# A change to a kernel

A Trainium2 kernel in raw Bass. Each change is traced through the code before it is run; then its result is given, and at the end why.

## The inputs

From the reference program:

~~~python
kernel_name = 'mk_conv_seq_d2_conv_nchw64_r4_cb755f'
~~~

The reference program's inputs, by name, type and shape:

~~~text
x: float32 [32, 16, 56, 56]
L0_conv_beta: float32 [16]
L1_conv_w_off: float32 [27, 16, 3, 3]
L1_conv_b_off: float32 [27]
L1_conv_w: float32 [16, 16, 3, 3]
L1_conv_b: float32 [16]
L1_conv_gamma: float32 [16]
L1_conv_beta: float32 [16]
~~~

## The kernel

This version passes the check below. Parts that the changes do not touch are left out, as marked.

~~~python
import concourse.bass as bass
from concourse import mybir
from contextlib import ExitStack
B, C, H, W = 32, 16, 56, 56
O = 16
KK = 9
HW = H * W
M_ALL = B * HW
GROUPS = 4
GB = B // GROUPS
PADW = W + 2
PADHW = (H + 2) * PADW
PAIRS = B // 2
UNIT_ROWS = 4
UNITS = H // UNIT_ROWS
N_UNITS = PAIRS * UNITS
UPX = UNIT_ROWS * W
WIN = 8
N_WIN = 15
BASE_WIN = 7
BASE_SHIFT = 4
STAGE_ROWS = UNIT_ROWS + 2 + WIN - 1
TOP = 64
NEAR = 2 * WIN
XT_ROWS = TOP + H + TOP
# ... lines 26 to 34 stand in the diff
Y_KINDS = 2 * WIN
VIEWS = H + 2
VIEW_ROWS = VIEWS + WIN - 1
STEPS = VIEWS // 2
SPAN = 19
LEFT = 6
RIGHT = 32 - LEFT
COLUMNS = tuple((first - LEFT, max(0, first - LEFT), min(W, first + RIGHT)) for first in range(0, W, SPAN))
GROUP = 5
G_SLOTS = 20
BLOCK = 8
BLOCKS = H // BLOCK
def program(nc, dr):
    fp32, f32r, i32 = mybir.dt.float32, mybir.dt.float32r, mybir.dt.int32
    ALU, ACT, AX = mybir.AluOpType, mybir.ActivationFunctionType, mybir.AxisListType
    def dram(name, offset, dims):
        return bass.AP(tensor=dr[name].tensor, offset=offset, ap=dims)
    def sub(tile, part, parts, offset, dims):
        pitch = tile[:].ap[0][0]
        return bass.AP(tensor=tile[:].tensor, offset=part * pitch + offset, ap=[[pitch, parts]] + dims)
    def peel(eng, count, body):
        body(0, False)
        with eng.Fori(1, count - 1) as it:
            body(it, False)
        body(count - 1, True)
# ... lines 60 to 63 left out
    with outer:
        def tools(stack):
            def sb(name, cols, dt=fp32, parts=128):
                return stack.enter_context(nc.sbuf_tensor(name, [parts, cols], dt))
            def ps(name, banks=1):
                return stack.enter_context(nc.psum_tensor(name, [128, 512 * banks], fp32))
            def sem(name):
                return stack.enter_context(nc.semaphore(name))
            return sb, ps, sem
        sb, ps, sem = tools(outer)
# ... lines 74 to 78 left out
        zeros = sb("zeros", XT_ROWS * C)
        image_tiles = ExitStack()
        sb, ps, sem = tools(image_tiles)
        X = sb("X", GROUPS * HW)
        XH = sb("XH", GROUPS * PADHW)
        with ExitStack() as st:
            sb, ps, sem = tools(st)
            CH = 448
            IT = GROUPS * HW // CH // 2
# ... lines 88 to 92 left out
            pix = [sb(f"pix{i}", 512, parts=112) for i in range(2)]
# ... lines 94 to 109 left out
            def _(sp):
                for g in range(GROUPS):
                    sp.dma_start(X[:, g * HW:(g + 1) * HW],
                                 dram("x", g * 128 * HW, [[HW, 128], [1, HW]])).then_inc(x_loaded[g], 16)
            @block.gpsimd
            def _(pool):
                pool.memset(XH[:, :], 0.0).then_inc(zeroed, 1)
                pool.memset(zeros[:, :], 0.0).then_inc(zeroed, 1)
                pool.wait_ge(zeroed, 2)
            @block.scalar
            def _(act):
                for tile, name in LOADS:
                    n = tile[:].shape[1]
                    act.dma_start(tile[:, :], dram(name, 0, [[n, 128], [1, n]])).then_inc(consts_loaded, 16)
# ... lines 124 to 139 left out
            def _(dve):
# ... lines 141 to 145 left out
                for g in range(GROUPS):
                    dve.wait_ge(x_loaded[g], 16)
                    last = nc.vector.reduce_sum(xs4[:, g:g + 1], X[:, g * HW:(g + 1) * HW], axis=AX.X)
# ... lines 149 to 152 left out
                for g in range(GROUPS):
                    v = X[:, g * HW:(g + 1) * HW]
# ... lines 155 to 233 left out
        with ExitStack() as st:
# ... lines 235 to 237 left out
            IT = H // ROWS
            xst = [sb(f"xst{i}", CH + W) for i in range(2)]
            xts = [sb(f"xts{i}", GB * ROWS * C, parts=W) for i in range(2)]
# ... lines 241 to 248 left out
            def _(pe):
                pe.wait_ge(padded, 2)
                def lead(c, g, yb):
                    wait(pe, with_beta, c - 1)
                    nc.tensor.matmul(ps_w[g % 2][:, 0:CH], wm[:, :], sub(X, 0, 128, g * HW + yb * CH, [[1, CH]]),
# ... lines 254 to 302 left out
            def _(sp):
                for first in (TOP - NEAR, TOP + H):
                    sp.dma_start(dram("xt", first * C, [[XT_ROW, W], [W * XT_ROW, B], [1, NEAR * C]]),
                                 sub(zeros, 0, W, 0, [[0, B], [1, NEAR * C]])).then_inc(stored_pads, 16)
                for row in (0, H + 1):
                    sp.dma_start(dram("xh", row * PADW, [[PADHW, 128], [128 * PADHW, GROUPS], [1, PADW]]),
                                 sub(XH, 0, 128, row * PADW, [[PADHW, GROUPS], [1, PADW]])).then_inc(stored_xh, 16)
                def body(yb, last):
                    for g in range(GROUPS):
                        sp.wait_ge(sorted_, yb * GROUPS + g + 1)
                        sp.dma_start(dram("xt", g * GB * W * XT_ROW + (TOP + yb * ROWS) * C,
# ... lines 314 to 316 left out
                        sp.dma_start(dram("xh", g * 128 * PADHW + (yb * ROWS + 1) * PADW, [[PADHW, 128], [1, ROWS * PADW]]),
# ... lines 318 to 325 left out
        with ExitStack() as st:
# ... lines 327 to 329 left out
            HALF = H // 2
            NCH = HALF // ROWS
# ... lines 332 to 334 left out
            x3 = [sb(f"x3{i}", H * PADW) for i in range(2)]
            om = [sb(f"om{i}", HALF * W) for i in range(2)]
# ... lines 337 to 342 left out
            def _(sp):
                sp.dma_start(woff[:, :], dram("woff", 0, [[3 * 2 * 32, 128], [1, 3 * 2 * 32]])).then_inc(w_loaded, 16)
                sp.dma_start(boff[:, :], dram("boff", 0, [[1, 128], [1, 1]])).then_inc(w_loaded, 16)
                def body(it, last):
                    for b in range(2):
                        pair = 2 * it + b
                        wait(sp, convolved, (pair - 1) * NCH)
                        for dy in range(3):
                            sp.dma_start(sub(x3[b], dy * 2 * C, 2 * C, 0, [[1, H * PADW]]),
                                         dram("xh", pair * 2 * C * PADHW + dy * PADW,
                                              [[PADHW, 2 * C], [1, H * PADW]])).then_inc(x3_loaded[b], 16)
# ... lines 354 to 359 left out
            def _(pe):
                pe.wait_ge(w_loaded, 32)
                pe.wait_ge(x3_padded, 2)
                def body(it, last):
                    for b in range(2):
                        pair = 2 * it + b
                        pe.wait_ge(x3_loaded[b], 48 * (it + 1))
                        for ch in range(NCH):
                            n = pair * NCH + ch
                            wait(pe, biased, n - 1)
                            for kx in range(3):
                                for j in range(4):
                                    i, h = j // 2, j % 2
                                    m = nc.tensor.matmul(ps_o[ch % 2][32 * j:32 * j + 32, 0:CH],
                                                         woff[:, (2 * kx + i) * 32:(2 * kx + i + 1) * 32],
                                                         sub(x3[b], 0, 128, (h * HALF + ch * ROWS) * PADW + kx,
# ... lines 376 to 380 left out
            def _(act):
                act.wait_ge(w_loaded, 32)
                def body(it, last):
                    for b in range(2):
                        pair = 2 * it + b
                        wait(act, om_stored[b], 64 * it)
                        for ch in range(NCH):
                            n = pair * NCH + ch
                            act.wait_ge(convolved, n + 1)
                            nc.scalar.activation(om[b][:, ch * CH:(ch + 1) * CH], ps_o[ch % 2][:, 0:CH],
                                                 ACT.Identity, bias=boff[:, 0:1]).then_inc(biased, 1)
                        act.wait_ge(biased, (pair + 1) * NCH)
                        for j in range(4):
                            i, h = j // 2, j % 2
                            act.dma_start(dram("om", (pair * 2 + i) * OM_IMG + h * HALF * W, [[HW, 32], [1, HALF * W]]),
                                          sub(om[b], 32 * j, 32, 0, [[1, HALF * W]])).then_inc(om_stored[b], 16)
                peel(act, PAIRS // 2, body)
                for b in range(2):
                    act.wait_ge(om_stored[b], 64 * PAIRS // 2)
        with ExitStack() as st:
            sb, ps, sem = tools(st)
            RPC = DCH // W
            HALF = DCH // 2
            oy = [sb(f"oy{i}", DCH) for i in range(2)]
            ox = [sb(f"ox{i}", DCH) for i in range(2)]
            logit = [sb(f"logit{i}", DCH) for i in range(2)]
            mask = [sb(f"mask{i}", DCH) for i in range(2)]
# ... lines 408 to 422 stand in the diff
                return sub(tile, 0, 128, 0, [[W, 2], [2 * W, RPC // 2], [1, W]])
            def sorted_rows(tile, first=0):
                return sub(tile, 0, 128, first * DCH, [[HALF, 2], [W, RPC // 2], [1, W]])
            @block.sync
# ... lines 427 to 453 stand in the diff
                    wait(act, low, n - 1)
                    nc.scalar.activation(sorted_rows(mask[b]), by_parity(logit[b]), ACT.Sigmoid).then_inc(masked, 1)
                    for r in range(WIN):
                        a = nc.scalar.activation(sorted_rows(tent_y[b], r), by_parity(oy[b]), ACT.Abs, bias=shift[:, r:r + 1])
                    a.then_inc(distant, 1)
                def back(n):
                    b = n % 2
                    act.wait_ge(scaled, n + 1)
                    wait(act, stored[b], 32 * (n // 2))
                    nc.scalar.copy(kinds(parts[b], 0, WIN), kinds(tent_y[b], 0, WIN)).then_inc(high, 1)
                def store(n):
# ... lines 465 to 490 stand in the diff
                        r = nc.vector.tensor_reduce(sub(ranges[k], 0, 128, n * RPC, [[1, RPC]]),
                                                    sub(tile, 0, 128, 0, [[W, RPC], [1, W]]), axis=AX.X, op=op)
                    r.then_inc(ranged, 1)
                    dve.wait_ge(distant, n + 1)
                    nc.vector.tensor_scalar(tent_y[b][:, :], tent_y[b][:, :], 1.0, 1.0,
                                            ALU.min, ALU.subtract).then_inc(capped, 1)
                    dve.wait_ge(capped, n + 1)
                    dve.wait_ge(masked, n + 1)
                    nc.vector.tensor_tensor(kinds(tent_y[b], 0, WIN), kinds(tent_y[b], 0, WIN),
                                            sub(mask[b], 0, 128, 0, [[0, WIN], [1, DCH]]), ALU.mult).then_inc(scaled, 1)
                    dve.wait_ge(high, n + 1)
                    nc.vector.tensor_tensor(kinds(parts[b], WIN, WIN), kinds(tent_y[b], 0, WIN),
                                            kinds(parts[b], 0, WIN).bitcast(fp32), ALU.subtract).then_inc(low, 1)
        with ExitStack() as st:
            sb, ps, sem = tools(st)
            ROW = TAPS_PX
            IMAGE = VIEW_ROWS * C
            sel32 = sb("sel32", 128)
            sel = sb("sel", 128, f32r)
            conv_w = sb("conv_w", KK * 32)
            conv_b = sb("conv_b", 1)
            at = sb("at", 1)
            stage = sb("stage", len(COLUMNS) * IMAGE)
            rows = [sb(f"rows{b}", KK * GROUP * W, f32r) for b in range(2)]
            place = [sb(f"place{b}", KK * GROUP * W) for b in range(2)]
# ... lines 516 to 526 left out
            rows_loaded = [sem(f"rows_loaded{b}") for b in range(2)]
            place_loaded = [sem(f"place_loaded{b}") for b in range(2)]
# ... lines 529 to 533 left out
            BATCHES = tuple((first, min(GROUP, STEPS - first)) for first in range(0, STEPS, GROUP))
            block = st.enter_context(nc.Block())
            def columns(v):
                first = 2 if v >= H + 1 else 1 if v >= H else 0
                end = 1 if v == 0 else 2 if v == 1 else 3
                return first * 3 * W, end * 3 * W
            def both(p):
                return columns(2 * p)[0], columns(2 * p + 1)[1]
            def two(tile, pitch, v, offset=0):
                lo, hi = columns(v)
                return sub(tile, 0, 128, offset + lo, [[pitch, 2], [1, hi - lo]])
            def taps(tile, part, parts, p, lo, hi):
                return sub(tile[p // GROUP % 2], part, parts, lo // W * GROUP * W + p % GROUP * W,
                           [[GROUP * W, (hi - lo) // W], [1, W]])
            def slot(v):
                return v % G_SLOTS * 2 * ROW
            def ahead(it, p, last):
                if p < STEPS:
                    return it, p
                return None if last else (it + 1, p - STEPS)
            def block_of(it, p):
                if p == BLOCK // 2:
                    return None
                at = (it, (p - BLOCK // 2 - 1) // (BLOCK // 2)) if p > BLOCK // 2 else (it - 1, BLOCKS - 1)
                if isinstance(at[0], int) and at[0] < 0:
                    return None
                return at + ((p - BLOCK // 2 - 1) % (BLOCK // 2) if p > BLOCK // 2 else p,)
            @block.sync
            def _(sp):
                def load_rows(pair, n):
                    first, count = BATCHES[n]
# ... lines 565 to 582 stand in the diff
                        for j, (x0, lo, hi) in enumerate(COLUMNS):
                            sp.dma_start(sub(stage, 32 * g + lo - x0, hi - lo, j * IMAGE + first * C, [[1, count * C]]),
                                         dram("xt", ((pair * 2 + g % 2) * W + lo) * XT_ROW + (TOP - 5 + first) * C,
                                              [[XT_ROW, hi - lo], [1, count * C]])).then_inc(stage_loaded[c], 16)
                def store(pair, n, blk):
                    sp.wait_ge(res_ready, n + 1)
                    for j in range(4):
                        i, h = j // 2, j % 2
                        sp.dma_start(dram("conv", (pair * 2 + i) * O * HW + (blk * BLOCK + h * UNIT_ROWS) * W,
                                          [[HW, O], [1, UPX]]), res[32 * j:32 * j + O, :]).then_inc(res_stored, 16)
                sp.wait_ge(cleared, 3)
                load_rows(0, 0)
                for c in range(len(BANDS)):
                    load_stage(0, c)
                def body(it, last):
                    for p in range(STEPS):
                        if p % GROUP == 0:
                            n = p // GROUP + 1
                            if n < len(BATCHES) or not last:
                                wait(sp, even_spread, STEPS * it + p)
                                load_rows(it + n // len(BATCHES), n % len(BATCHES))
                        for c, (first, count) in enumerate(BANDS):
                            if p == (min(first + count, VIEWS) - 1) // 2 and not last:
                                sp.wait_ge(sampled, STEPS * it + p + 1)
                                load_stage(it + 1, c)
                        if done := block_of(it, p):
                            if done[2] == BLOCK // 2 - 1:
                                store(done[0], BLOCKS * done[0] + done[1], done[1])
                peel(sp, PAIRS, body)
                store(PAIRS - 1, BLOCKS * PAIRS - 1, BLOCKS - 1)
                sp.wait_ge(res_stored, 64 * BLOCKS * PAIRS)
            @block.gpsimd
            def _(pool):
                for tile in (stage[:, :], rows[0][:, :].bitcast(fp32), rows[1][:, :].bitcast(fp32)):
                    pool.memset(tile, 0.0).then_inc(cleared, 1)
            @block.tensor
            def _(pe):
                pe.wait_ge(cast, 1)
                pe.wait_ge(consts_loaded, 16 * len(LOADS))
# ... lines 622 to 628 stand in the diff
                    lo, hi = columns(2 * p)
                    for i in range(2):
                        m = nc.tensor.matmul(ps_even_y[:, i * 512 + lo:i * 512 + hi], sel[32 * i:32 * i + 32, :],
                                             taps(rows, 32 * i, 32, p, lo, hi), start=True, stop=True)
                    m.then_inc(even_spread, 1)
                def spread_odd(it, p, i):
                    n = STEPS * it + p
                    wait(pe, odd_kept, 2 * n + i)
                    lo, hi = columns(2 * p + 1)
                    g = 2 + i
                    nc.tensor.matmul(ps_odd_y[:, lo:hi], sel[32 * g:32 * g + 32, :], taps(rows, 32 * g, 32, p, lo, hi),
                                     start=True, stop=True).then_inc(odd_spread, 1)
                def sample(it, p):
                    n = STEPS * it + p
                    for c, (first, count) in enumerate(BANDS):
                        if p == max(0, (first - WIN + 1) // 2):
                            pe.wait_ge(stage_loaded[c], 16 * 4 * len(COLUMNS) * (it + 1))
                    pe.wait_ge(tent_ready, n + 1)
                    wait(pe, even_kept, n)
                    wait(pe, odd_weighted, n)
                    for j, (x0, x_lo, x_hi) in enumerate(COLUMNS):
                        first, count = SPAN * j, min(SPAN, W - SPAN * j)
                        for g in range(4):
                            i, v = g % 2, 2 * p + g // 2
                            lo, hi = columns(v)
                            dims = [[W, (hi - lo) // W], [1, count]]
                            m = nc.tensor.matmul(sub(ps_v[g // 2], 0, 128, i * 512 + lo + first, dims),
                                                 stage[32 * g:32 * g + 32, j * IMAGE + v * C:j * IMAGE + (v + WIN) * C],
                                                 sub(tent_x[p % 3], 32 * g, 32, lo + first, dims), start=True, stop=True)
                    m.then_inc(sampled, 1)
                def reduce(it, blk, t):
# ... lines 660 to 662 left out
                    for k in range(2 * t, KK if t == BLOCK // 2 - 1 else 2 * t + 2):
                        ky = k // 3
                        for piece in range(2):
                            for j in range(4):
                                i, h = j // 2, j % 2
                                v = BLOCK * blk + UNIT_ROWS * h + ky
                                whole = min(UNIT_ROWS, G_SLOTS - v % G_SLOTS)
                                first, count = ((0, whole), (whole, UNIT_ROWS - whole))[piece]
                                if count:
                                    m = nc.tensor.matmul(
                                        ps_r[32 * j:32 * j + 32, first * W:(first + count) * W],
                                        conv_w[:, k * 32:(k + 1) * 32],
                                        sub(G, 0, 128, slot(v + first) + i * ROW + k * W, [[2 * ROW, count], [1, W]]),
                                        start=(k == 0), stop=(k == KK - 1), skip_group_check=True)
                        if k == KK - 1:
# ... lines 678 to 684 left out
                        sample(it, p)
                        spread_even(it, p)
                        if to:
                            rows_ready(*to)
                            spread_odd(*to, 0)
                        if at := block_of(it, p):
                            if at[2] == 0:
                                pe.wait_ge(even_weighted, STEPS * at[0] + BLOCK // 2 * (at[1] + 1) + 1)
                            reduce(*at)
                        if to:
                            spread_odd(*to, 1)
                peel(pe, PAIRS, body)
                pe.wait_ge(even_weighted, STEPS * PAIRS)
                for t in range(BLOCK // 2):
                    reduce(PAIRS - 1, BLOCKS - 1, t)
            @block.scalar
            def _(act):
                for tile, name in LOADS:
                    n = tile[:].shape[1]
                    act.dma_start(tile[:, :], dram(name, 0, [[n, 128], [1, n]])).then_inc(consts_loaded, 16)
                act.wait_ge(consts_loaded, 16 * len(LOADS))
                nc.scalar.copy(sel[:, :], sel32[:, :]).then_inc(cast, 1)
                def distance(it, p):
# ... lines 708 to 714 stand in the diff
                                         taps(place, 0, 128, p, lo, hi), ACT.Abs, bias=at[:, 0:1]).then_inc(distant, 1)
                def keep_odd(it, p, i):
                    n = STEPS * it + p
                    act.wait_ge(odd_spread, 2 * n + i + 1)
                    if i == 0:
                        wait(act, odd_weighted, n - 1)
                    lo, hi = columns(2 * p + 1)
                    nc.scalar.copy(odd_y[p % 3][:, i * ROW + lo:i * ROW + hi], ps_odd_y[:, lo:hi]).then_inc(odd_kept, 1)
                def keep_even(it, p):
                    n = STEPS * it + p
                    act.wait_ge(sampled, n + 1)
                    wait(act, even_weighted, n - 1)
                    nc.scalar.copy(two(even_v[p % 3], ROW, 2 * p), two(ps_v[0], 512, 2 * p)).then_inc(even_kept, 1)
                def result(n):
                    act.wait_ge(reduced, n + 1)
                    wait(act, res_stored, 64 * n)
                    nc.scalar.activation(res[:, :], ps_r[:, 0:UPX], ACT.Identity, bias=conv_b[:, 0:1]).then_inc(res_ready, 1)
                distance(0, 0)
                keep_odd(0, 0, 0)
                distance(0, 1)
                keep_odd(0, 0, 1)
                def body(it, last):
                    for p in range(STEPS):
# ... lines 738 to 790 left out
        with ExitStack() as st:
# ... lines 792 to 796 left out
            ranges = sb("ranges", len(RANGES) * 2 * KK * H, parts=PAIRS)
            unit_range = sb("unit_range", len(RANGES) * UNITS, parts=PAIRS)
            wide = sb("wide", 2 * UNITS, parts=PAIRS)
            bounds = sb("bounds", 2 * N_WIN, parts=PAIRS)
            need = sb("need", 2 * PU, parts=PAIRS)
            flags = sb("flags", FLAGS + 2, parts=PAIRS)
            tables = sb("tables", 2 * TABLE, parts=1)
            needed, ordinal = (tables[0:1, k * TABLE:(k + 1) * TABLE] for k in range(2))
            all_flags = sb("all_flags", PAIRS * FLAGS, parts=1)
            turn_of = sb("turn_of", TABLE, i32, parts=1)
            any_unit = sb("any_unit", N_UNITS, i32, parts=1)
            any_pair = sb("any_pair", PAIRS, i32, parts=1)
            outside_at = sb("outside_at", N_WIN, i32, parts=1)
            outside_at32 = sb("outside_at32", N_WIN, parts=1)
            far_any = sb("far_any", 1, parts=1)
            any_far = sb("any_far", 1, i32, parts=1)
            xsel = sb("xsel", 5 * 128, parts=64)
            xwin_bias = sb("xwin_bias", N_WIN)
            xconv_w = sb("xconv_w", KK * 32)
            xstage = [sb(f"xstage{i}", STAGE_ROWS * C) for i in range(2)]
            xrows = sb("xrows", KK * UPX, parts=64)
# ... lines 818 to 821 left out
            before, added_to = sb("before", UPX // 2), sb("added_to", UPX // 2)
# ... lines 823 to 830 left out
            def windows(eng, work):
                eng.wait_ge(S["x_tables"], 5)
                with eng.Fori(0, PAIRS) as pair:
                    some = eng.value_load(any_pair[0:1, bass.ds(pair, 1)], min_val=0, max_val=1)
                    with eng.If(some > 0):
                        with eng.Fori(0, UNITS) as u:
                            some_u = eng.value_load(any_unit[0:1, bass.ds(pair * UNITS + u, 1)], min_val=0, max_val=1)
                            with eng.If(some_u > 0):
                                with eng.Fori(0, N_WIN) as win:
                                    turn = eng.value_load(turn_of[0:1, bass.ds((pair * UNITS + u) * N_WIN + win, 1)],
                                                          min_val=0, max_val=TABLE)
                                    with eng.If(turn > 0):
                                        work(turn, pair, u, win)
# ... lines 844 to 846 left out
            def conv_quarters(tile, pair, u):
                for j in range(4):
                    i, h = j // 2, j % 2
                    yield (dram("conv", (pair * 2 + i) * O * HW + u * UPX + h * (UPX // 2), [[HW, O], [1, UPX // 2]]),
                           sub(tile, 32 * j, O, 0, [[1, UPX // 2]]))
            @block.sync
            def _(sp):
                for k, name in enumerate(RANGES):
                    n = 2 * KK * H
                    sp.dma_start(sub(ranges, 0, PAIRS, k * n, [[1, n]]), dram(name, 0, [[n, PAIRS], [1, n]])).then_inc(S["x_ranges"], 16)
                sp.dma_start(bounds[:, :], dram("bounds", 0, [[2 * N_WIN, PAIRS], [1, 2 * N_WIN]])).then_inc(S["x_ranges"], 16)
                sp.wait_ge(S["x_step"], 15)
                sp.dma_start(dram("needed", 0, [[PU, PAIRS], [1, PU]]), need[:, PU:]).then_inc(S["x_need_stored"], 16)
                sp.dma_start(dram("needed", TABLE, [[FLAGS, PAIRS], [1, FLAGS]]), flags[:, 0:FLAGS]).then_inc(S["x_need_stored"], 16)
                sp.wait_ge(S["x_need_stored"], 32)
                sp.dma_start(all_flags[:, :], dram("needed", TABLE, [[PAIRS * FLAGS, 1], [1, PAIRS * FLAGS]])
                             ).then_inc(S["x_need_loaded"], 16)
                sp.dma_start(needed, dram("needed", 0, [[TABLE, 1], [1, TABLE]])).then_inc(S["x_need_loaded"], 16)
# ... lines 865 to 867 left out
                with sp.If(far > 0):
                    for a, z in ((0, TOP - NEAR), (TOP + H + NEAR, XT_ROWS)):
                        sp.dma_start(dram("xt", a * C, [[XT_ROW, W], [W * XT_ROW, B], [1, (z - a) * C]]),
                                     sub(zeros, 0, W, 0, [[0, B], [1, (z - a) * C]])).then_inc(S["x_pads"], 16)
                    sp.wait_ge(S["x_pads"], 32)
                sp.nop()
                def work(turn, pair, u, win):
                    for i in range(2):
                        sp.dma_start(sub(xstage[i], 64 * i, W, 0, [[1, STAGE_ROWS * C]]),
                                     dram("xt", (pair * 2 + i) * W * XT_ROW + (TOP - 1 - 60 + u * UNIT_ROWS + win * WIN) * C,
                                          [[XT_ROW, W], [1, STAGE_ROWS * C]])).then_inc(S["x_loaded"], 16)
                    for part, kind in ((0, 1), (2, 0), (32, 2)):
                        sp.dma_start(sub(xrows, part, 2, 0, [[UPX, KK], [1, UPX]]),
                                     dram("om", pair * 2 * OM_IMG + kind * KK * HW + u * UPX,
                                          [[OM_IMG, 2], [HW, KK], [1, UPX]])).then_inc(S["x_loaded"], 16)
                    for there, here in conv_quarters(before, pair, u):
                        sp.dma_start(here, there).then_inc(S["x_before"], 16)
                    sp.wait_ge(S["x_added"], turn)
                    sp.sem_inc(S["x_turn"], 1)
                    for there, here in conv_quarters(added_to, pair, u):
                        sp.dma_start(there, here).then_inc(S["x_stored"], 16)
# ... lines 889 to 896 left out
            def _(dve):
# ... lines 898 to 903 left out
                n = 2 * KK * H
                for k, op in enumerate((ALU.max, ALU.min, ALU.max, ALU.min)):
                    step(nc.vector.tensor_reduce(unit_range[:, k * UNITS:(k + 1) * UNITS],
                                                 sub(ranges, 0, PAIRS, k * n, [[UNIT_ROWS, UNITS], [H, 2 * KK], [1, UNIT_ROWS]]),
                                                 axis=AX.XY, op=op))
                for k, op, bound in ((0, ALU.is_gt, float(RIGHT - SPAN - 1)), (1, ALU.is_lt, float(1 - LEFT))):
# ... lines 910 to 921 left out
                for k, first in enumerate((0, BASE_WIN + 2)):
                    step(nc.vector.tensor_reduce(flags[:, FLAGS + k:FLAGS + k + 1],
                                                 sub(need, 0, PAIRS, PU + first, [[N_WIN, UNITS], [1, BASE_WIN - 1]]),
# ... lines 925 to 938 left out
                def work(turn, pair, u, win):
# ... lines 940 to 963 left out
            def _(act):
                for tile, name in ((xsel, "xsel"), (xwin_bias, "win_bias"), (xconv_w, "conv_w"), (outside, "outside"),
                                   (outside_at32, "outside_at")):
                    parts, n = tile[:].shape
                    act.dma_start(tile[:, :], dram(name, 0, [[n, parts], [1, n]])).then_inc(S["x_consts"], 16)
                act.wait_ge(S["x_cleared"], 5)
                act.dma_start(xrows[4:6, :], dram("xfixed", 0, [[KK * UPX, 2], [1, KK * UPX]])).then_inc(S["x_fixed"], 16)
                act.wait_ge(S["x_consts"], 80)
                def work(turn, pair, u, win):
# ... lines 973 to 982 left out
            def _(pe):
# ... lines 984 to 986 left out
                taps = lambda q: sub(xrows, 0, 64, q * W, [[UPX, KK], [1, W]])
                def work(turn, pair, u, win):
                    pe.wait_ge(S["x_loaded"], 80 * turn)
                    pe.wait_ge(S["x_masked"], turn)
                    for q in range(UNIT_ROWS):
# ... lines 992 to 1000 left out
                        for i in range(2):
                            for ky in range(3):
                                m = nc.tensor.matmul(xps_v[:, i * 512 + ky * 3 * W:i * 512 + (ky + 1) * 3 * W],
                                                     xstage[i][:, (q + ky) * C:(q + ky + WIN) * C],
                                                     xtent[:, ky * 3 * W:(ky + 1) * 3 * W], start=True, stop=True)
                        m.then_inc(Q["x_sampled"][q], 1)
                    pe.wait_ge(Q["x_weighted"][UNIT_ROWS - 1], turn)
                    for k in range(KK):
                        for j in range(4):
                            i, h = j // 2, j % 2
                            m = nc.tensor.matmul(xps_r[32 * j:32 * j + 32, 0:UPX // 2], xconv_w[:, k * 32:(k + 1) * 32],
                                                 sub(xG, 0, 128, (i * UNIT_ROWS + 2 * h) * ROW + k * W, [[ROW, 2], [1, W]]),
                                                 start=(k == 0), stop=(k == KK - 1))
                    m.then_inc(S["x_reduced"], 1)
                windows(pe, work)
        with ExitStack() as st:
            sb, ps, sem = tools(st)
            CH = 448
            NCH = GROUPS * HW // CH
            PER = HW // CH
# ... lines 1021 to 1023 left out
            X = sb("conv_out", GROUPS * HW)
            XH = sb("image", GROUPS * PADHW)
            y = [sb(f"y{i}", HW) for i in range(2)]
            ps_s = [ps("ps_mean"), ps("ps_var")]
            loaded = [sem(f"conv_loaded{g}") for g in range(GROUPS)]
# ... lines 1029 to 1034 left out
            def _(sp):
                for g in range(GROUPS):
                    sp.dma_start(X[:, g * HW:(g + 1) * HW],
                                 dram("conv", g * 128 * HW, [[HW, 128], [1, HW]])).then_inc(loaded[g], 16)
                for g in range(GROUPS):
                    sp.dma_start(XH[:, g * PADHW:(g + 1) * PADHW],
                                 dram("xh", g * 128 * PADHW, [[PADHW, 128], [1, PADHW]])).then_inc(image_loaded[g], 16)
                for g in range(GROUPS):
                    sp.wait_ge(added, g + 1)
                    sp.dma_start(dram("out", g * 128 * HW, [[HW, 128], [1, HW]]), y[g % 2][:, :]).then_inc(out_stored[g % 2], 16)
# ... lines 1045 to 1053 left out
            def _(act):
# ... lines 1055 to 1057 left out
                for g in range(GROUPS):
                    wait(act, out_stored[g % 2], 16 * (g // 2))
                    nc.scalar.activation(y[g % 2][:, :], X[:, g * HW:(g + 1) * HW], ACT.Relu, scale=t[:, 8:9],
                                         bias=t[:, 10:11]).then_inc(activated, 1)
            @block.vector
            def _(dve):
# ... lines 1064 to 1068 left out
                for c in range(NCH):
                    if c % PER == 0:
                        dve.wait_ge(loaded[c // PER], 16)
# ... lines 1072 to 1080 left out
                step(nc.vector.tensor_scalar(t[:, 3:4], ps_s[1][:, 0:1], 1.0 / GB, 1e-5, ALU.mult, ALU.add))
                dve.wait_ge(act_step, 1)
                step(nc.vector.reciprocal(t[:, 5:6], t[:, 4:5]))
                step(nc.vector.scalar_tensor_tensor(t[:, 6:7], t[:, 5:6], t[:, 3:4], t[:, 4:5],
                                                    ALU.mult, ALU.add))
                step(nc.vector.reciprocal(t[:, 7:8], t[:, 6:7]))
                step(nc.vector.tensor_scalar(t[:, 8:9], t[:, 7:8], 2.0, vecs[:, 1:2], ALU.mult, ALU.mult))
                step(nc.vector.tensor_tensor(t[:, 9:10], t[:, 0:1], t[:, 8:9], ALU.mult))
                step(nc.vector.tensor_tensor(t[:, 10:11], vecs[:, 2:3], t[:, 9:10], ALU.subtract))
                for g in range(GROUPS):
                    dve.wait_ge(image_loaded[g], 16)
                    dve.wait_ge(activated, g + 1)
                    nc.vector.tensor_tensor(y[g % 2][:, :].rearrange("p (r w) -> p r w", w=W),
                                            y[g % 2][:, :].rearrange("p (r w) -> p r w", w=W),
                                            sub(XH, 0, 128, g * PADHW + PADW + 1, [[PADW, H], [1, W]]),
                                            ALU.add).then_inc(added, 1)
def shape_constants():
    import numpy as np
    f = np.float32
    p = np.arange(128)
    img, ch = p // C, p % C
    eye = np.eye(128, dtype=f)
    out = {"ident": eye, "same_image": (img[:, None] == img[None]).astype(f),
           "same_channel": (ch[:, None] == ch[None]).astype(f), "eps_eye": (1e-5 * eye).astype(f),
# ... lines 1105 to 1112 stand in the diff
    at = (np.arange(KK) % 3 - 1)[:, None] + np.arange(W)[None]
    xsel = np.zeros((64, 5, 128), f)
    for i in range(2):
        xsel[i, 0, 64 * i:64 * i + 64] = 1.0
        xsel[2 + i, 1 + i, :] = 1.0
        xsel[32 + i, 3 + i, :] = 1.0
    xsel[4, 0, :] = 1.0
    xsel[5, 0, :] = -(m % 64)
    out["xsel"] = xsel.reshape(64, 5 * 128)
    xfixed = np.ones((2, KK, UNIT_ROWS, W), f)
    xfixed[0] = at[:, None, :]
    out["xfixed"] = xfixed.reshape(2, KK * UPX)
    out["win_bias"] = -(WIN * np.arange(N_WIN)[None, :] - 60 + (p // C)[:, None]).astype(f)
    start = np.minimum(np.arange(W) // SPAN, len(COLUMNS) - 1) * SPAN
    off = p[:, None] % 64 - start[None]
    outside = np.ones((128, 2, KK, W), f)
    outside[:, 0] = ((off < -LEFT) | (off >= RIGHT))[:, None]
    out["outside"] = outside.reshape(128, 2 * TAPS_PX)
    out["outside_at"] = np.where(np.arange(N_WIN) == BASE_WIN, 0, TAPS_PX).astype(f).reshape(1, N_WIN)
    big = 3e38
    j = np.arange(N_WIN)
    start = WIN * j - 60
    hi = np.where(j > BASE_WIN, start - 1, big).astype(f)
    lo = np.where(j < BASE_WIN, start + WIN, -big).astype(f)
    out["bounds"] = np.broadcast_to(np.stack([hi, lo])[None], (PAIRS, 2, N_WIN)).copy().reshape(PAIRS, 2 * N_WIN)
    return out
def kernel(x, L0_conv_beta, L1_conv_w_off, L1_conv_b_off, L1_conv_w, L1_conv_b, L1_conv_gamma, L1_conv_beta):
    import numpy as np
    import concourse.bacc as bacc
    from concourse.bass_utils import run_bass_kernel_spmd
    f = np.float32
    arrays = shape_constants()
    arrays["x"] = np.ascontiguousarray(x)
    w_off, w = np.asarray(L1_conv_w_off), np.asarray(L1_conv_w)
    tile = lambda v: np.tile(np.asarray(v), GB)
    vecs = np.zeros((128, 4), f)
    for n, v in enumerate((L0_conv_beta, L1_conv_gamma, L1_conv_beta)):
        vecs[:, n] = tile(v)
    arrays["vecs"] = vecs
    woff = np.zeros((4, 2, C, 3, 2, 32), f)
    boff = np.zeros((4, 32), f)
    for i in range(2):
        woff[:3, i, :, :, i, :3 * KK] = w_off.transpose(2, 1, 3, 0)
    boff[:, :3 * KK] = np.asarray(L1_conv_b_off)[None]
    arrays["woff"] = woff.reshape(128, 3 * 2 * 32)
    arrays["boff"] = boff.reshape(128, 1)
    conv_w = np.zeros((WIN, C, KK, 32), f)
    conv_w[:, :, :, :O] = w.reshape(O, C, KK).transpose(1, 2, 0)[None]
    arrays["conv_w"] = conv_w.reshape(128, KK * 32)
    conv_b = np.zeros((4, 32), f)
    conv_b[:, :O] = np.asarray(L1_conv_b)[None]
    arrays["conv_b"] = conv_b.reshape(128, 1)
    nc = bacc.Bacc("TRN2", target_bir_lowering=False, num_devices=1)
# ... lines 1166 to 1172 stand in the diff
    program(nc, dr)
    r = run_bass_kernel_spmd(nc, [{f"in_{n}": a for n, a in arrays.items()}], core_ids=[0])
    return r.results[0]["out"]
~~~

## The check

Each version is built for the chip and then run in the instruction-level simulator with its race detector on. The run must end, and the outputs must be finite and agree with the reference within bounds. A version can fail by a data race, a semaphore race, a deadlock, NaN or inf, wrong values, a read of memory that it has not written, or a refusal by the build. The simulator fills memory that was never written with NaN and refuses most reads of bytes that still belong to an earlier tile. The race detector takes semaphore waits and drains, with what follows from them, as order. Queue order serves between TensorE's matmuls and transposes, except in the row-tile case below; on another engine it does not order a compute instruction's write after an earlier compute instruction's read, whatever the distance. It also counts as data races, when nothing orders them, two engines on one PSUM bank and 32-partition quadrant, reads included; two matmuls from different row tiles of one tiling mode into one bank and quadrant; and two Pool instructions in which different Q7 cores both read or both write the same 16 partitions, the cores being counted from each operand's start partition. A wait on an engine's compute instruction covers its earlier compute instructions. Most reads of SBUF or PSUM bytes last written under another tensor's name are refused, padding included.

## Change 1, to the kernel above

~~~diff
--- before.py
+++ after.py
@@ -26,9 +26,11 @@
 XT_ROW = XT_ROWS * C
 PLANE = B * KK * HW
 OM_IMG = 32 * HW
-DENSE = PLANE // 128
-DCH = 784
-CHUNKS = DENSE // DCH
+DCH = HW // 4
+HALF_IMG = HW // 2
+TAP_STRIDE = B * HALF_IMG
+PARITY_STRIDE = KK * TAP_STRIDE + W
+KIND_STRIDE = 2 * PARITY_STRIDE
 RANGES = ("oy_max", "oy_min", "ox_max", "ox_min")
 NT = 10
 TAPS_PX = KK * W
@@ -408,15 +410,19 @@
             px = [sb(f"px{i}", DCH) for i in range(2)]
             tent_y = [sb(f"tent_y{i}", WIN * DCH) for i in range(2)]
             parts = [sb(f"parts{i}", Y_KINDS * DCH, f32r) for i in range(2)]
-            shift, column, tap_shift = sb("shift", WIN), sb("column", W), sb("tap_shift", CHUNKS)
-            ranges = [sb(n, DENSE // W) for n in RANGES]
-            grid_loaded = sem("grid_loaded")
+            shift, column = sb("shift", WIN), sb("column", W)
+            ranges = [sb(n, KK * RPC) for n in RANGES]
+            grid_loaded, edges_stored = sem("grid_loaded"), sem("edges_stored")
             loaded = [sem(f"loaded{i}") for i in range(2)]
             stored = [sem(f"stored{i}") for i in range(2)]
             px_stored = [sem(f"px_stored{i}") for i in range(2)]
             masked, distant, placed, capped, scaled, ranged, high, low, ranges_stored = [sem(n) for n in (
                 "masked", "distant", "placed", "capped", "scaled", "ranged", "high", "low", "ranges_stored")]
             block = st.enter_context(nc.Block())
+            def there(tap, q):
+                ky = tap // 3
+                parity = (q + ky) % 2
+                return parity * PARITY_STRIDE + tap * TAP_STRIDE + (q + ky - parity) // 2 * W
             def kinds(tile, first, count):
                 return sub(tile, 0, 128, first * DCH, [[DCH, count], [1, DCH]])
             def by_parity(tile):
@@ -427,27 +433,32 @@
             def _(sp):
                 sp.dma_start(shift[:, :], dram("shift", 0, [[WIN, 128], [1, WIN]])).then_inc(grid_loaded, 16)
                 sp.dma_start(column[:, :], dram("column", 0, [[W, 128], [1, W]])).then_inc(grid_loaded, 16)
-                sp.dma_start(tap_shift[:, :], dram("tap_shift", 0, [[CHUNKS, 128], [1, CHUNKS]])).then_inc(grid_loaded, 16)
-                for n in range(CHUNKS):
+                first, apart = 3 * TAP_STRIDE, PARITY_STRIDE + 3 * TAP_STRIDE
+                sp.dma_start(dram("px", first, [[apart, 2], [1, W]]), zeros[0:2, 0:W]).then_inc(edges_stored, 16)
+                sp.dma_start(dram("parts", first, [[KIND_STRIDE, Y_KINDS], [apart, 2], [1, W]]),
+                             sub(zeros, 0, Y_KINDS, 0, [[W, 2], [1, W]])).then_inc(edges_stored, 16)
+                for n in range(KK):
                     b = n % 2
                     wait(sp, low, n - 1)
                     for tile, kind in ((logit[b], 2), (oy[b], 0), (ox[b], 1)):
-                        sp.dma_start(tile[:, :], dram("om", kind * KK * HW + n * DCH,
-                                                      [[OM_IMG, B], [DENSE, 128 // B], [1, DCH]])).then_inc(loaded[b], 16)
+                        sp.dma_start(tile[:, :], dram("om", (kind * KK + n) * HW,
+                                                      [[OM_IMG, B], [DCH, 4], [1, DCH]])).then_inc(loaded[b], 16)
                     sp.wait_ge(placed, n + 1)
                     for q in range(2):
-                        sp.dma_start(dram("px", q * PLANE // 2 + n * HALF, [[DENSE // 2, 128], [1, HALF]]),
+                        sp.dma_start(dram("px", there(n, q), [[HALF, 128], [1, HALF]]),
                                      px[b][:, q * HALF:(q + 1) * HALF]).then_inc(px_stored[b], 16)
-                sp.wait_ge(ranged, CHUNKS)
-                for tile, name in zip(ranges, RANGES):
-                    sp.dma_start(dram(name, 0, [[DENSE // W, 128], [1, DENSE // W]]), tile[:, :]).then_inc(ranges_stored, 16)
+                    sp.wait_ge(ranged, n + 1)
+                    for tile, name in zip(ranges, RANGES):
+                        sp.dma_start(dram(name, n * H, [[KK * H, B], [RPC, 4], [1, RPC]]),
+                                     tile[:, n * RPC:(n + 1) * RPC]).then_inc(ranges_stored, 16)
                 for b in range(2):
-                    sp.wait_ge(stored[b], 32 * ((CHUNKS + 1 - b) // 2))
-                    sp.wait_ge(px_stored[b], 32 * ((CHUNKS + 1 - b) // 2))
-                sp.wait_ge(ranges_stored, 16 * len(RANGES))
+                    sp.wait_ge(stored[b], 32 * ((KK + 1 - b) // 2))
+                    sp.wait_ge(px_stored[b], 32 * ((KK + 1 - b) // 2))
+                sp.wait_ge(ranges_stored, 16 * KK * len(RANGES))
+                sp.wait_ge(edges_stored, 32)
             @block.scalar
             def _(act):
-                act.wait_ge(grid_loaded, 48)
+                act.wait_ge(grid_loaded, 32)
                 def front(n):
                     b = n % 2
                     act.wait_ge(loaded[b], 48 * (n // 2 + 1))
@@ -465,26 +476,26 @@
                     b = n % 2
                     act.wait_ge(low, n + 1)
                     for q in range(2):
-                        act.dma_start(dram("parts", q * PLANE // 2 + n * HALF, [[DENSE // 2, 128], [PLANE, Y_KINDS], [1, HALF]]),
+                        act.dma_start(dram("parts", there(n, q), [[HALF, 128], [KIND_STRIDE, Y_KINDS], [1, HALF]]),
                                       sub(parts[b], 0, 128, q * HALF, [[DCH, Y_KINDS], [1, HALF]]).bitcast(fp32)
                                       ).then_inc(stored[b], 16)
                 front(0)
-                for n in range(CHUNKS):
-                    if n + 1 < CHUNKS:
+                for n in range(KK):
+                    if n + 1 < KK:
                         front(n + 1)
                     back(n)
                     store(n)
             @block.vector
             def _(dve):
-                dve.wait_ge(grid_loaded, 48)
-                for n in range(CHUNKS):
+                dve.wait_ge(grid_loaded, 32)
+                for n in range(KK):
                     b = n % 2
                     dve.wait_ge(loaded[b], 48 * (n // 2 + 1))
                     wait(dve, px_stored[b], 32 * (n // 2))
                     for q in range(2):
                         x = nc.vector.scalar_tensor_tensor(sub(px[b], 0, 128, q * HALF, [[W, RPC // 2], [1, W]]),
                                                            sub(ox[b], 0, 128, q * W, [[2 * W, RPC // 2], [1, W]]),
-                                                           tap_shift[:, n:n + 1],
+                                                           float(n % 3 - 1),
                                                            sub(column, 0, 128, 0, [[0, RPC // 2], [1, W]]), ALU.add, ALU.add)
                     x.then_inc(placed, 1)
                     for k, (tile, op) in enumerate(((oy[b], ALU.max), (oy[b], ALU.min), (ox[b], ALU.max), (ox[b], ALU.min))):
@@ -565,18 +576,14 @@
                     b = n % 2
                     for parity in range(2):
                         for i in range(2):
-                            g = 2 * parity + i
-                            for ky in range(3):
-                                q = (parity - ky) % 2
-                                there = (q * PLANE // 2 + (pair * 2 + i) * (KK * HW // 2) + ky * 3 * (HW // 2)
-                                         + (first + (0, parity - 1, -1)[ky]) * W)
-                                here = ky * 3 * GROUP * W
-                                sp.dma_start(sub(place[b], 32 * g, 32, here, [[GROUP * W, 3], [1, count * W]]),
-                                             dram("px", there, [[0, 32], [HW // 2, 3], [1, count * W]])
-                                             ).then_inc(place_loaded[b], 16)
-                                sp.dma_start(sub(rows[b], 32 * g, Y_KINDS, here, [[GROUP * W, 3], [1, count * W]]).bitcast(fp32),
-                                             dram("parts", there, [[PLANE, Y_KINDS], [HW // 2, 3], [1, count * W]])
-                                             ).then_inc(rows_loaded[b], 16)
+                            part = 64 * parity + 32 * i
+                            there = parity * PARITY_STRIDE + (pair * 2 + i) * HALF_IMG + first * W
+                            sp.dma_start(sub(place[b], part, 32, 0, [[GROUP * W, KK], [1, count * W]]),
+                                         dram("px", there, [[0, 32], [TAP_STRIDE, KK], [1, count * W]])
+                                         ).then_inc(place_loaded[b], 16)
+                            sp.dma_start(sub(rows[b], part, Y_KINDS, 0, [[GROUP * W, KK], [1, count * W]]).bitcast(fp32),
+                                         dram("parts", there, [[KIND_STRIDE, Y_KINDS], [TAP_STRIDE, KK], [1, count * W]])
+                                         ).then_inc(rows_loaded[b], 16)
                 def load_stage(pair, c):
                     first, count = BANDS[c]
                     for g in range(4):
@@ -622,7 +629,7 @@
                 def rows_ready(it, p):
                     if p % GROUP == 0:
                         n = p // GROUP
-                        pe.wait_ge(rows_loaded[n % 2], 16 * 12 * (len(BATCHES) // 2 * it + n // 2 + 1))
+                        pe.wait_ge(rows_loaded[n % 2], 16 * 4 * (len(BATCHES) // 2 * it + n // 2 + 1))
                 def spread_even(it, p):
                     n = STEPS * it + p
                     wait(pe, even_weighted, n)
@@ -708,7 +715,7 @@
                     n = STEPS * it + p
                     if p % GROUP == 0:
                         k = p // GROUP
-                        act.wait_ge(place_loaded[k % 2], 16 * 12 * (len(BATCHES) // 2 * it + k // 2 + 1))
+                        act.wait_ge(place_loaded[k % 2], 16 * 4 * (len(BATCHES) // 2 * it + k // 2 + 1))
                     wait(act, tent_ready, n - 1)
                     lo, hi = both(p)
                     nc.scalar.activation(sub(dist_x[p % 3], 0, 128, lo, [[W, (hi - lo) // W], [1, W]]),
@@ -1105,8 +1112,6 @@
            "shrink": (0.9 + 0.1 * eye).astype(f)}
     out["shift"] = np.broadcast_to(BASE_SHIFT - np.arange(WIN, dtype=f), (128, WIN)).copy()
     out["column"] = np.broadcast_to((np.arange(W) % SPAN).astype(f), (128, W)).copy()
-    first = (np.arange(128) % (128 // B) * DENSE)[:, None] + np.arange(CHUNKS)[None] * DCH
-    out["tap_shift"] = (first // HW % 3 - 1).astype(f)
     out["at"] = (LEFT - p % 32).astype(f).reshape(128, 1)
     m = np.arange(128)
     out["sel"] = ((p[:, None] % 32 < Y_KINDS) & (p[:, None] % WIN == m[None] // C)).astype(f)
@@ -1166,7 +1171,7 @@
     fp32 = mybir.dt.float32
     dr = {n: nc.dram_tensor(f"in_{n}", a.shape, fp32, kind="ExternalInput").ap() for n, a in arrays.items()}
     for name, size, dt in (("xt", B * W * XT_ROW, fp32), ("xh", B * C * PADHW, fp32), ("om", B * OM_IMG, fp32),
-                           ("parts", Y_KINDS * PLANE, fp32), ("px", PLANE, fp32), *((n, PLANE // W, fp32) for n in RANGES),
+                           ("parts", Y_KINDS * KIND_STRIDE, fp32), ("px", KIND_STRIDE, fp32), *((n, PLANE // W, fp32) for n in RANGES),
                            ("conv", B * O * HW, fp32), ("needed", N_UNITS * N_WIN + PAIRS * (UNITS + 2), fp32)):
         dr[name] = nc.dram_tensor(f"scratch_{name}", (size,), dt, kind="Internal").ap()
     dr["out"] = nc.dram_tensor("out", (B, O, H, W), fp32, kind="ExternalOutput").ap()
~~~

### Trace

1. The diff, hunk by hunk.
 - Constants: `DENSE` and `CHUNKS` go; `DCH = HW // 4`, `HALF_IMG`, `TAP_STRIDE`, `PARITY_STRIDE` and `KIND_STRIDE` come.
 - Offset phase, set-up: `tap_shift` goes, `ranges` are resized, semaphore `edges_stored` and function `there` are added.
 - SP: the `tap_shift` load goes; two zero stores are added; `om` loads, `px` stores and range stores get new addresses; a `ranged` wait moves into the loop; final counts change.
 - ScalarE and VectorE: `grid_loaded` 48 becomes 32; `parts` store address; loops over `KK`; an immediate replaces `tap_shift`.
 - Sampling phase: `load_rows` issues 4+4 DMAs per batch instead of 12+12; the PE and ScalarE waits go from `16 * 12` to `16 * 4`.
 - Host: the `tap_shift` array goes; `parts` and `px` sizes change.

2. Numbers. HW = 3136, DCH = 784 (the old value), HALF = 392, RPC = 14, HALF_IMG = 1568, TAP_STRIDE = 50176, PARITY_STRIDE = 451584 + 56 = 451640, KIND_STRIDE = 903280. `ranges` columns: 9*14 = 126, and the old 7056/56 is 126 too. SBUF use falls by the `tap_shift` tile, so space is not in question.

3. Does the `om` load still feed the right pixels? `(kind * KK + n) * HW` with `[[OM_IMG, B], [DCH, 4], [1, DCH]]` puts image m, quarter s of tap n in partition 4m+s. A quarter has 14 rows, an even number, so row parity inside the chunk is parity in the image. One chunk is now one tap on all partitions, so `float(n % 3 - 1)` is kx-1 everywhere: n = 0 gives -1, n = 4 gives 0, n = 8 gives 1. The Trainium skill's scalar-operand section allows an fp32 immediate as a scalar operand. The remark that `s3s3d3_tt` has no immediate concerns the layout of three 3-D patterns; these operands have two free dims, and the op is a scalar-carrying one.

4. Does `there` match the reader? Row y = 2r+q belongs to view v = y+ky, step v//2 = r + (q+ky-parity)/2. Shifts for (ky, q): (0,0) parity 0, shift 0; (0,1) parity 1, shift 0; (1,0) parity 1, shift 0; (1,1) parity 0, shift 1; (2,0) parity 0, shift 1; (2,1) parity 1, shift 1. Partition 4m+s adds 392(4m+s) = 1568m + 7s*56, so row r of image m falls at r plus the shift. The reader takes `parity * PARITY_STRIDE + (pair * 2 + i) * HALF_IMG + first * W` with `[TAP_STRIDE, KK]`, step by step from the same origin. They agree.

5. With shift 1, image m's step 28 lands on image m+1's step 0. Do two writes collide there? A shift-1 tap never has a step 0 of its own: parity 0, taps 3 to 8, cover steps 1..28. A collision needs a shift-1 tap followed by a shift-0 tap in one parity. Parity 0 has shifts 0,0,0,1,1,1,1,1,1; parity 1 has 0,0,0,0,0,0,1,1,1. No such order, and tap 8 spills into the 56 extra elements of its parity. No two stores share a byte.

6. Which bytes stay unwritten? Only the first 56 at each 0-to-1 boundary: 3*TAP_STRIDE in parity 0, and PARITY_STRIDE + 6*TAP_STRIDE in parity 1. The zero stores start at `first = 3 * TAP_STRIDE` and step `apart = PARITY_STRIDE + 3 * TAP_STRIDE`, reaching exactly PARITY_STRIDE + 6*TAP_STRIDE. For `parts` all 16 kinds are covered by `[KIND_STRIDE, Y_KINDS]`. Every scratch element has one writer.

7. The zero source: `zeros` belongs to `outer`, was memset under its own name in the first phase with `pool.wait_ge(zeroed, 2)`, and already feeds the `xt` pads. It has 184*16 = 2944 columns, and 16 partitions by 112 columns are read. `edges_stored` is waited at 32, both DMAs in full.

8. Bounds on the last read: parity 1, tap 8, image 31, `first` 25, `count` 4 ends at PARITY_STRIDE + 8*50176 + 48608 + 29*56 = PARITY_STRIDE + 451640 = KIND_STRIDE, the size of `px` exactly. For kind 15 of `parts` the end is 16*KIND_STRIDE. In bounds.

9. Are foreign rows consumed as results? At p = 0, `columns(0)` keeps ky 0 and `columns(1)` keeps ky 0,1; at p = 28, `columns(56)` keeps ky 1,2 and `columns(57)` ky 2. These are the valid sets from step 4. `distance` reads the union `both(p)`, so it meets a neighbour's row, for example parity 0, tap 3, p = 0; that row is finite, and for image 0 it is the zero edge.

10. Does the new `sp.wait_ge(ranged, n + 1)` close a cycle? VectorE emits `ranged` for n right after `placed`, with no wait between. VectorE reaches chunk n after finishing n-1, which needs `back(n-1)`, which follows `front(n)`, which needs only the loads of n already issued. Then `low` is n and SP's next wait, `low >= n` at trip n+1, is met. Trips 0 and 1 ask for -1 and 0; trip 8 asks for 7. No cycle.

11. Range stores: `n * H` with `[[KK * H, B], [RPC, 4], [1, RPC]]` gives 504m + 56n + 14s, the image, tap, row order that the later reader takes with 1008 per pair. The source slice is 14 columns written by four reduces, the last carrying `ranged`; later reduces write other columns. `ranges_stored` ends at 16*9*4 = 576 and is waited at 576. The three-dim side is on DRAM against a two-dim tile, the same split as the `om` load in reverse; the shapes hold equal element counts.

12. Counts in the sampling phase: four (parity, i) turns each add 16 to `rows_loaded[b]` and 16 to `place_loaded[b]`, 64 per batch. Six batches (five of 5, one of 4) give three per buffer per pair. First wait 64; pair 1, batch 3: 64*(3+1+1) = 320, the fifth batch in buffer 1; last: 64*48 = 3072. Partitions 64*parity + 32*i equal the old 32*g. Reuse is still guarded by `even_spread`, and all nine taps of `place` are filled for the steps read.

13. Phase end: `stored[0]` gets five chunks, 160, and `stored[1]` four, 128; the waits compute the same, and likewise for `px_stored`. `grid_loaded` has two DMAs, 32, matching both waits.

14. Weighing: no fault was met. The riskiest new access is the overlapping step-28/step-0 row layout, closed by the shift order of step 5 and the edge stores with `apart`. Left are acceptance of the range store's pattern and of the float immediate by the builder, both likely. The forecast is a pass.

Verdict before the run: it passes the check (chance of passing: 90 in 100).

### Result

The version passed the check. It also gave the right result on a Trainium2 chip.

## Why change 1 passed

A near version produced NaN or inf:

~~~text
NonfiniteError: scratch_px has 1792 nan elements, 2.2222222222222223%
~~~

From that version to this one:

~~~diff
--- before.py
+++ after.py
@@ -413,5 +413,5 @@
             shift, column = sb("shift", WIN), sb("column", W)
             ranges = [sb(n, KK * RPC) for n in RANGES]
-            grid_loaded = sem("grid_loaded")
+            grid_loaded, edges_stored = sem("grid_loaded"), sem("edges_stored")
             loaded = [sem(f"loaded{i}") for i in range(2)]
             stored = [sem(f"stored{i}") for i in range(2)]
@@ -434,4 +434,8 @@
                 sp.dma_start(shift[:, :], dram("shift", 0, [[WIN, 128], [1, WIN]])).then_inc(grid_loaded, 16)
                 sp.dma_start(column[:, :], dram("column", 0, [[W, 128], [1, W]])).then_inc(grid_loaded, 16)
+                first, apart = 3 * TAP_STRIDE, PARITY_STRIDE + 3 * TAP_STRIDE
+                sp.dma_start(dram("px", first, [[apart, 2], [1, W]]), zeros[0:2, 0:W]).then_inc(edges_stored, 16)
+                sp.dma_start(dram("parts", first, [[KIND_STRIDE, Y_KINDS], [apart, 2], [1, W]]),
+                             sub(zeros, 0, Y_KINDS, 0, [[W, 2], [1, W]])).then_inc(edges_stored, 16)
                 for n in range(KK):
                     b = n % 2
@@ -452,4 +456,5 @@
                     sp.wait_ge(px_stored[b], 32 * ((KK + 1 - b) // 2))
                 sp.wait_ge(ranges_stored, 16 * KK * len(RANGES))
+                sp.wait_ge(edges_stored, 32)
             @block.scalar
             def _(act):
~~~

The most fragile place is the new `px`/`parts` layout. Taps with `there` shift 1 fill steps 1..28 of an image's 28-step slots, so their last row falls on step 0 of the next slot, and the first such tap of each parity stores nothing at step 0 of image 0.

In parity 0 the shifts are 0,0,0,1,1,1,1,1,1; in parity 1 they are 0,0,0,0,0,0,1,1,1. No two stores overlap, but 56 elements at `3 * TAP_STRIDE` and 56 at `PARITY_STRIDE + 6 * TAP_STRIDE` get no store in the tap loop. `load_rows` still reads them.

The stores at `first`, stepped by `apart`, hit exactly these two rows, for `px` and for all `Y_KINDS` kinds of `parts`; `sp.wait_ge(edges_stored, 32)` makes both land before the phase ends.

The near version lacks only these lines. Its message counts 1792 NaN elements at 2.22 %, hence 80640 read: 32 × 9 × 280, the `px` load of a five-step batch. 1792 is 32 × 56, one unwritten row broadcast to 32 partitions. Likely this is pair 0, image 0, tap 3 of parity 0; the message does not name the load.

The deciding rule comes from the check: never-written memory holds NaN, so the near version was refused on reading it.

The trace in hindsight. Step 6 decided it: it found both unwritten rows and matched them to `first` and `apart`. Step 5 rightly showed that nothing overlaps.

Step 10 is false where it says `front(n)` "needs only the loads of n already issued": `front` also has `wait(act, low, n - 1)`. That wait asks for chunk n-2, which VectorE finishes before chunk n-1, so no cycle arises.

The recounted numbers of steps 2, 8, 12 and 13 hold: 126 columns (the old width too, so step 1's "resized" is only a new expression), end at PARITY_STRIDE + 451640 = 903280, 64 per batch up to 3072, 160 and 128. The pass settles step 14's doubts about the range store's pattern and the float immediate, and the chip run agrees.

To carry over. When a scratch layout is shifted so that a reader can use one uniform stride, list the elements that the shifted stores no longer reach and check that something writes each one the reader's rectangle covers, even where the values are later dropped.
